# A change to a kernel

A Trainium2 kernel in raw Bass. Each change is traced through the code before it is run; then its result is given, and at the end why.

## The inputs

From the reference program:

~~~python
kernel_name = 'mk_decoder_preln_d1_seqx_r2_9cd521'
~~~

The reference program's inputs, by name, type and shape:

~~~text
x: float32 [2, 2048, 512]
ctx_1024: float32 [2, 77, 512]
mask_BxS2_ik0: int32 [2, 77]
L0_attn_Wq: float32 [1024, 512]
L0_attn_Wk: float32 [1024, 512]
L0_attn_Wv: float32 [1024, 512]
L0_attn_Wo: float32 [512, 1024]
L0_attn_rel_bias: float32 [32, 16]
L0_xattn_Wq: float32 [512, 512]
L0_xattn_bq: float32 [512]
L0_xattn_Wk: float32 [512, 512]
L0_xattn_bk: float32 [512]
L0_xattn_Wv: float32 [512, 512]
L0_xattn_bv: float32 [512]
L0_xattn_Wo: float32 [512, 512]
L0_xattn_bo: float32 [512]
L0_ffn_routing_token: float32 [512]
L0_ffn_gamma_light: float32 [512]
L0_ffn_w1_light: float32 [512, 256]
L0_ffn_b1_light: float32 [256]
L0_ffn_w2_light: float32 [256, 512]
L0_ffn_b2_light: float32 [512]
L0_ffn_gamma_heavy: float32 [512]
L0_ffn_w1_heavy: float32 [512, 2048]
L0_ffn_b1_heavy: float32 [2048]
L0_ffn_w2_heavy: float32 [2048, 512]
L0_ffn_b2_heavy: float32 [512]
~~~

## The kernel

This version passes the check below. Parts that the changes do not touch are left out, as marked.

~~~python
from contextlib import ExitStack
import concourse.bass as bass
from concourse import mybir
F32 = mybir.dt.float32
F32R = mybir.dt.float32r
I32 = mybir.dt.int32
U32 = mybir.dt.uint32
ALU = mybir.AluOpType
ACT = mybir.ActivationFunctionType
AX = mybir.AxisListType
P = 128
NB, S, D = 2, 2048, 512
H, DK = 16, 64
INNER = H * DK
KT = D // P
# ... lines 16 to 25 left out
RT = 512
# ... lines 27 to 36 left out
def segments(step):
    qb, kt = divmod(step, NT)
    near = near_columns(step)
    if near is None:
# ... lines 41 to 63 left out
def attention(nc, io, scr):
    with ExitStack() as c:
        def sb(name, shape, dt=F32):
            return c.enter_context(nc.sbuf_tensor(name, shape, dt))
# ... lines 68 to 101 left out
        x_in = c_q[:, 0:2 * D].rearrange("p (a d) -> p a d", d=D)
        xn = c_q[:, 2 * D:4 * D].rearrange("p (a d) -> p a d", d=D)
# ... lines 104 to 109 left out
        ps = c.enter_context(nc.psum_tensor("ps", [P, 8, 512], F32))
# ... lines 111 to 116 left out
        names = """const_ready consts_in bias_max bias_table bias_mm bias_stored wv_in wv_hi wv_lo stat
# ... lines 118 to 121 left out
            ctx_raw ctx near_tab held ctx_stored zeros lead""".split()
# ... lines 123 to 154 left out
        def _(pool):
# ... lines 156 to 171 left out
            def context(n, qb):
                pool.wait_ge(s["recip_in"], 64 * n + 32 * qb + 32)
                pool.wait_ge(s["ctx_raw"], 2 * n + qb + 1)
                pool.tensor_tensor(ctx_out[:], ctx_out[:], sums[:], ALU.mult).then_inc(s["ctx"], 1)
            def head(n, k, side):
                carry, own, nxt, prep = parts(n)
                if prep:
                    pool.wait_ge(s["w_hi"], n + 3)
                    pool.tensor_tensor(w_lo[:], w_in[:], w_hi[:].bitcast(F32), ALU.subtract).then_inc(s["w_split"], 1)
                if not own:
                    return
                for st in range(STEPS):
# ... lines 184 to 192 left out
                    if kt == 1:
                        past(pool, s["sum_out"], 2 * n + qb - 1)
                        pool.tensor_tensor(acc[:, qb, :], probs[:, (st - 1) % PT_RING, :], pr, ALU.add).then_inc(s["summed"], 2)
                    else:
                        pool.wait_ge(s["summed"], n * STEPS + st)
                        pool.tensor_tensor(acc[:, qb, :], acc[:, qb, :], pr, ALU.add).then_inc(s["summed"], 1)
# ... lines 199 to 201 left out
        def _(sp):
# ... lines 203 to 207 left out
            for n in s["xn_stored"] + s["vstored"]:
                sp.sem_inc(n, 1)
# ... lines 210 to 214 left out
            def norms(b, batch):
                for t in range(NT):
                    if b or t >= 2:
                        sp.wait_ge(s["xn"], b * NT + t - 1)
                    sp.dma_start(x_in[:, t % 2, :], x_rows[batch * NT + t]).then_inc(s["x_in"][t % 2], 16)
# ... lines 220 to 233 left out
            for q in range(BLOCKS):
                sp.sem_inc(s["xn_ready"][q], 32)
            def guard(m, side, half):
                sp.wait_ge(s["neg_ready"], 2 * m + half + 1)
                sp.sem_inc(s["held"], 1)
# ... lines 239 to 258 left out
            def divisors(n, qb):
# ... lines 260 to 264 left out
                sp.sem_inc(s["held"], 1)
# ... lines 266 to 276 left out
            def xn_block(tb, reload):
# ... lines 278 to 282 left out
                else:
                    sp.sem_inc(s["xn_ready"][tb], 32)
            def head(n, side, h_next=None, h_weights=None, reload=False):
# ... lines 286 to 292 left out
                if h_weights is not None:
# ... lines 294 to 301 left out
                if h_weights is not None:
# ... lines 303 to 305 left out
                if h_weights is not None:
# ... lines 307 to 310 left out
                if h_weights is not None:
# ... lines 312 to 334 left out
        def _(pe):
# ... lines 336 to 339 left out
            with pe.Fori(0, NB) as b:
# ... lines 341 to 348 left out
                def values(t):
# ... lines 350 to 353 left out
                    for half in range(2):
# ... lines 355 to 357 left out
                        for at, (k, i, j) in enumerate(TERMS):
                            mm = pe.matmul(ps[:, 2 + v % 4, :], xs[i][:, k, t * P:(t + 1) * P],
                                           (wv_hi, wv_lo)[j][:, k, half * 512:(half + 1) * 512],
                                           start=at == 0, stop=at == len(TERMS) - 1)
# ... lines 362 to 480 left out
        def _(act):
            act.wait_ge(s["bias_mm"], 1)
            act.wait_ge(s["bias_max"], 1)
            act.activation(rtab, ps[0:H, MX, :], ACT.Identity, bias=rconst[:, 2:3]).then_inc(s["bias_table"], 1)
            act.wait_ge(s["wv_in"], 16)
            act.copy(wv_hi, wv_in).then_inc(s["wv_hi"], 1)
            with act.Fori(0, NB) as b:
                def hi(t):
# ... lines 489 to 492 left out
                    act.copy(xn_hi[:, :, t * P:(t + 1) * P], ps[:, t % 2, :].rearrange("p (k n) -> p k n", k=KT)).then_inc(s["xhi"], 1)
                def vout(t):
                    g = b * NT + t
                    act.wait_ge(s["vstored"][t % 2], b * (8 * NT) + 16 * (t // 2) + 1)
                    for half in range(2):
                        act.wait_ge(s["vps"], 2 * g + half + 1)
                        act.copy(v_out[:, t % 2, half * 512:(half + 1) * 512], ps[:, 2 + (2 * t + half) % 4, :]).then_inc(s["vout"], 1)
# ... lines 500 to 503 left out
                for t in range(NT + 1):
                    if t < NT:
                        hi(t)
# ... lines 507 to 509 left out
            def split_w(m):
                act.wait_ge(s["w_in"], 16 * (m + 1))
                past(act, s["proj"], 4 * m)
                act.copy(w_hi[:], w_in[:]).then_inc(s["w_hi"], 1)
            def take_out(m, tb):
# ... lines 515 to 519 left out
                act.copy(c_q[0:64, cols].bitcast(F32R), ps[0:64, proj_bank(m, tb), :]).then_inc(s["q_hi"], 1)
            def keys_out(m, tb):
                bank = proj_bank(m, tb)
                act.copy(c_d[64:128, LOOKBACK + tb * 512:LOOKBACK + (tb + 1) * 512], ps[64:128, bank, :]).then_inc(s["k_own"], 1)
                act.copy(c_k[0:64, tb * 512:(tb + 1) * 512].bitcast(F32R), ps[64:128, bank, :]).then_inc(s["k_hi"], 1)
            def step_hi(m, tb):
                act.wait_ge(s["step"], 4 * m + tb + 1)
                act.copy(c_d[0:64, LOOKBACK + tb * 512:LOOKBACK + (tb + 1) * 512].bitcast(F32R), ps[0:64, proj_bank(m, tb), :]).then_inc(s["step_hi"], 1)
            def sums_out(n, qb):
                act.wait_ge(s["summ"], 2 * n + qb + 1)
                past(act, s["ctx"], 2 * n + qb)
                act.copy(sums[:, 0:QUARTER], ps[:, PB, 0:QUARTER]).then_inc(s["sum_out"], 1)
            def values_out(n, qb):
                act.wait_ge(s["pved"], n * STEPS + NT * (qb + 1))
                past(act, s["ctx_stored"], 32 * (2 * n + qb))
                act.copy(ctx_out[:], ps[:, PV, :]).then_inc(s["ctx_raw"], 1)
            def exp(n, k, side, st):
# ... lines 537 to 544 left out
                for a, z, which in segments(st):
                    if which == "near":
                        ins = act.activation(probs[:, st % PT_RING, a:z], near_s[:, st % 2, 0:z - a], ACT.Exp)
                    else:
                        bias = {"before": far_bias[:, side, 1:2], "after": far_bias[:, side, 0:1]}[which]
                        ins = act.activation(probs[:, st % PT_RING, a:z], sc[:, a:z], ACT.Exp, bias=bias)
# ... lines 551 to 593 left out
        def _(dve):
# ... lines 595 to 598 left out
            dve.tensor_scalar(rconst[:, 0:2], rb_t[:, FAR_AFTER:BUCKETS:BUCKETS // 2], rconst[:, 2:3], None, ALU.add).then_inc(s["bias_table"], 1)
            dve.wait_ge(s["wv_hi"], 1)
            dve.tensor_tensor(wv_lo, wv_in, wv_hi.bitcast(F32), ALU.subtract).then_inc(s["wv_lo"], 1)
            with dve.Fori(0, NB) as b:
                def stat(t):
# ... lines 604 to 607 left out
                    dve.sem_inc(s["held"], 1)
                    dve.bn_aggr(moments[:, t % 2, :], stats[:, t % 2, :]).then_inc(s["moment"], 1)
                    dve.wait_ge(s["moment"], g + 1)
                    dve.tensor_scalar(rstd[:, t % 2, 0:1], moments[:, t % 2, 1:2], EPS, None, ALU.add).then_inc(s["rstd1"], 1)
                def norm(t):
# ... lines 613 to 616 left out
                    dve.tensor_scalar(xn[:, t % 2, :], x_in[:, t % 2, :], moments[:, t % 2, 0:1], rstd[:, t % 2, 1:2],
                                      ALU.subtract, ALU.mult).then_inc(s["xn"], 1)
                def lo(t):
                    g = b * NT + t
                    dve.wait_ge(s["xhi"], g + 1)
                    dve.tensor_tensor(xn_lo[:, :, t * P:(t + 1) * P], ps[:, t % 2, :].rearrange("p (k n) -> p k n", k=KT),
                                      xn_hi[:, :, t * P:(t + 1) * P].bitcast(F32), ALU.subtract).then_inc(s["xlo"], 1)
# ... lines 624 to 626 left out
                for t in range(NT):
# ... lines 628 to 631 left out
                    lo(t)
# ... lines 633 to 635 left out
            def largest(n, side, g, pair):
                late, qt = max_tile(g)
                m = n + 1 if late else n
                at = NT * 2 * m + 2 * qt + pair
                dve.wait_ge(s["maxed"], at + 1)
# ... lines 641 to 647 left out
            def near(n, k, side, st):
# ... lines 649 to 655 left out
                dve.tensor_tensor(near_s[:, st % 2, 0:z - a], sc, near_bias[:, side, j0:j0 + z - a], ALU.add).then_inc(s["biased"], 1)
            def queries_low(m, tb):
                cols = slice(tb * 512, (tb + 1) * 512)
                dve.wait_ge(s["q_hi"], 4 * m + tb + 1)
                dve.tensor_tensor(c_q[64:128, cols].bitcast(F32R), ps[0:64, proj_bank(m, tb), :], c_q[0:64, cols], ALU.subtract).then_inc(s["q_lo"], 1)
            def step(m, tb):
# ... lines 662 to 664 left out
                dve.tensor_tensor(ps[0:64, bank, :], ps[64:128, bank, :], c_d[64:128, tb * 512:(tb + 1) * 512], ALU.subtract).then_inc(s["step"], 1)
            def step_lo(m, tb):
                cols = slice(tb * 512, (tb + 1) * 512)
                dve.wait_ge(s["step_hi"], 4 * m + tb + 1)
                dve.tensor_tensor(c_k[64:128, cols].bitcast(F32R), ps[0:64, proj_bank(m, tb), :], c_d[0:64, LOOKBACK + tb * 512:LOOKBACK + (tb + 1) * 512],
                                  ALU.subtract).then_inc(s["step_lo"], 1)
# ... lines 671 to 710 left out
                    if g == LAST_MAX and own:
                        guards(n, 1)
                    if g in RECIP_GROUPS:
                        qb = RECIP_GROUPS[g]
                        if own if qb == 0 else carry:
                            reciprocals(n if qb == 0 else n - 1, qb)
            heads(dve, head)
            reciprocals(NH - 1, 1)
    return all_of(s)
def all_of(s):
    return [x for v in s.values() for x in (v if isinstance(v, tuple) else (v,))]
TB = 4
NTILES = NB * NT
NBLK = NTILES // TB
CD, CL, CH, CK = 512, 77, 16, 32
CM = CD // P
HPT = P // CK
LIGHT = 256
LM = LIGHT // P
MASKED = -1e20
AGES = 4
def middle(nc, io, scr):
    with ExitStack() as c:
        def sb(name, shape, dt=F32):
            return c.enter_context(nc.sbuf_tensor("m_" + name, shape, dt))
        def sem(name):
            return nc.alloc_semaphore("m_" + name)
        wo = sb("wo", [P, INNER // P, D])
        wo_hi, wo_lo = (sb(n, [P, INNER // P, D], F32R) for n in ("wo_hi", "wo_lo"))
        ctx_hi, ctx_lo = (sb(n, [P, 2, INNER // P, P], F32R) for n in ("ctx_hi", "ctx_lo"))
        wq2, wk2, wv2, wo2 = (sb(n, [P, KT, CD]) for n in ("wq2", "wk2", "wv2", "wo2"))
        bq, bk = sb("bq", [P, CM]), sb("bk", [P, CM])
        bo, b2, route = (sb(n, [P, D]) for n in ("bo", "b2", "route"))
        bv = sb("bv", [CL, CD])
        enc = sb("enc", [P, NB, KT, CL])
        mask_i = sb("mask_i", [P, NB, CL], I32)
        keep, drop = sb("keep", [P, NB, CL]), sb("drop", [P, NB, CL])
        k2 = sb("k2", [P, NB, CM, HPT * CL])
# ... lines 749 to 770 stand in the diff
        ident = sb("ident", [P, P])
        ps = c.enter_context(nc.psum_tensor("m_ps", [P, 8, 512], F32))
# ... lines 773 to 779 stand in the diff
        block = c.enter_context(nc.Block())
        rows_in = io["x"].rearrange("b (t p) d -> (b t) p d", p=P)
        scr_ctx = scr["ctx"].rearrange("b h e s -> b (h e) s").rearrange("b (k p) (t s) -> b t p k s", p=P, s=P)
        scr_r3 = scr["r3"].rearrange("(j p) d -> j p d", p=P)
        scr_xb = scr["xb"].rearrange("(j p) d -> j p d", p=P)
        scr_t3 = scr["t3"].rearrange("a p k (j n) -> a j p k n", n=P)
        LOADS_KV = [(wk2, "wk2"), (wv2, "wv2"), (bk, "bk")]
        LOADS_1 = [(wo, "wo"), (wq2, "wq2"), (bq, "bq")]
        LOADS_2 = [(wo2, "wo2")]
        ROWS_1 = [(bo, "bo")]
        ROWS_2 = [(b2, "b2l"), (route, "route")]
        N_KV = 16 * (len(LOADS_KV) + 3)
        N_1 = 16 * (len(LOADS_1) + len(ROWS_1))
        N_2 = 16 * (len(LOADS_2) + len(ROWS_2))
        def known(count):
            return not isinstance(count, int) or count > 0
        def iterations(engine, iteration):
            for j in range(2 * TB):
                iteration(j, j % TB, lambda age, j=j: age <= j, True)
            with engine.Fori(2, NBLK - 1) as i:
                for a in range(TB):
                    iteration(i * TB + a, a, lambda age: True, True)
            for j in range(NTILES - TB, NTILES + AGES - 1):
                iteration(j, j % TB, lambda age, j=j: j - age < NTILES, j + 1 < NTILES)
        def loaded(j, a):
            return (j - a) * 8 + 16 * (a // 2 + 1)
        def stored_before(tile, a):
            return (tile - a % 2) * 8
        @block.sync
        def _(sp):
            for dst, name in LOADS_KV:
                sp.dma_start(dst[:], io[name]).then_inc(s["weights_kv"], 16)
            sp.dma_start(enc[:], io["enc"].rearrange("b p k c -> p b k c")).then_inc(s["weights_kv"], 16)
            sp.dma_start(mask_i[:], io["mask"].partition_broadcast(P)).then_inc(s["weights_kv"], 16)
            sp.dma_start(bv[:], io["bv"].partition_broadcast(CL)).then_inc(s["weights_kv"], 16)
            for t in range(2):
                sp.dma_start(ctx[:, t, :, :], scr_ctx[0, t]).then_inc(s["ctx_in"][t], 16)
                sp.dma_start(x[:, t, :], rows_in[t]).then_inc(s["x_in"][t], 16)
# ... lines 818 to 825 left out
            def iteration(j, a, here, more):
                side, other = a % 2, 1 - a % 2
                if here(0) and (not isinstance(j, int) or j + 2 < NTILES):
                    sp.wait_ge(s["ctx_lo"], j + 1)
                    sp.dma_start(ctx[:, side, :, :], scr_ctx[(j + 2) // NT, (j + 2) % NT]).then_inc(s["ctx_in"][side], 16)
                if here(3):
                    sp.wait_ge(s["r3"], j - 2)
                    sp.dma_start(scr_r3[j - 3], r3[:, other, :]).then_inc(s["r3_stored"][other], 16)
                    if a == 2:
                        sp.dma_start(scr["s"][(j - 6) // TB], sdot[:]).then_inc(s["s_stored"], 16)
                    sp.wait_ge(s["xb2"], j - 2)
                if more and (not isinstance(j, int) or j > 0):
                    sp.dma_start(x[:, (a + 1) % 4, :], rows_in[j + 1]).then_inc(s["x_in"][other], 16)
                if here(3):
                    sp.wait_ge(s["t3_lo"], j - 2)
                    sp.dma_start(scr_t3[0, j - 3], t3_hi[:, other, :, :].bitcast(F32)).then_inc(s["t3_stored"][other], 16)
                    sp.dma_start(scr_t3[1, j - 3], t3_lo[:, other, :, :].bitcast(F32)).then_inc(s["t3_stored"][other], 16)
                if here(2):
                    sp.wait_ge(s["xb2"], j - 1)
# ... lines 845 to 852 left out
        def _(pool):
            pool.memset(expo[:], -0.5)
            pool.memset(k2[:], 0.0).then_inc(s["zero"], 1)
# ... lines 856 to 860 left out
            for b in range(NB):
                pool.wait_ge(s["k2"], b + 1)
                for m in range(CM):
                    keys = k2[:, b, m, :].rearrange("p (h c) -> p h c", c=CL)
                    ins = pool.tensor_tensor(keys, keys, keep[:, b, :].unsqueeze(1).to_broadcast([P, HPT, CL]), ALU.mult)
                ins.then_inc(s["k2_kept"], 1)
# ... lines 867 to 869 left out
            def context_lo(j, a):
                pool.wait_ge(s["ctx_hi"], j + 1)
                pool.tensor_tensor(ctx_lo[:, a % 2, :, :], ctx[:, a % 2, :, :], ctx_hi[:, a % 2, :, :].bitcast(F32), ALU.subtract).then_inc(s["ctx_lo"], 1)
            def iteration(j, a, here, more):
                if here(3):
                    pool.wait_ge(s["sq1"], j - 2)
                    pool.tensor_tensor(sq[:, 1:2], sq[:, 1:2], expo[:], ALU.pow).then_inc(s["sq2"], 1)
                if more:
                    context_lo(j + 1, a + 1)
                if a == 2 and here(2):
                    pool.wait_ge(s["v2"], NB)
                    if known(j - 2):
                        pool.wait_ge(s["o2mm"], j - 2)
                        pool.sem_inc(s["held_pool"], 1)
                    pool.tensor_copy(v2_now[:], v2[:, (j - 2) // NT, :]).then_inc(s["v2_now"], 1)
                if here(0):
                    pool.wait_ge(s["ep1"], j + 1)
                    pool.tensor_tensor(rs[:, 0:1], rs[:, 0:1], expo[:], ALU.pow).then_inc(s["pw1"], 1)
                    pool.wait_ge(s["pw1"], j + 1)
                    if known(j):
                        pool.wait_ge(s["xn1"], j)
                    pool.sem_inc(s["held_pool"], 1)
                    pool.tensor_scalar(shift[:, 0:1], rs[:, 0:1], mom[:, 0, 0:1], -1.0, ALU.mult, ALU.mult).then_inc(s["sh1"], 1)
                    if known(j - 3):
                        pool.wait_ge(s["xb_stored"][a % 2], (j - a % 2) * 8 - 16)
                    pool.tensor_tensor(xb[:, a, :], x[:, a, :], bo[:], ALU.add).then_inc(s["xb1"], 1)
                if here(2):
                    pool.wait_ge(s["ep2"], j - 1)
                    pool.tensor_tensor(rs[:, 1:2], rs[:, 1:2], expo[:], ALU.pow).then_inc(s["pw2"], 1)
                    pool.wait_ge(s["pw2"], j - 1)
                    if known(j - 2):
                        pool.wait_ge(s["xn3"], j - 2)
                    pool.sem_inc(s["held_pool"], 1)
                    pool.tensor_scalar(shift[:, 1:2], rs[:, 1:2], mom[:, 1, 0:1], -1.0, ALU.mult, ALU.mult).then_inc(s["sh2"], 1)
                    pool.tensor_tensor(xb[:, (a + 2) % 4, :], x[:, (a + 2) % 4, :], b2[:], ALU.add).then_inc(s["xb2"], 1)
            context_lo(0, 0)
            iterations(pool, iteration)
        @block.tensor
        def _(pe):
            pe.wait_ge(s["weights_kv"], N_KV)
            pe.wait_ge(s["const"], 1)
            for b in range(NB):
                if b:
                    pe.wait_ge(s["k2"], b)
                for m in range(CM):
                    for k in range(KT):
                        mm = pe.matmul(ps[:, m, 0:CL], wk2[:, k, m * P:(m + 1) * P], enc[:, b, k, :], start=k == 0, stop=k == KT - 1)
                mm.then_inc(s["k2mm"], 1)
                if b:
                    pe.wait_ge(s["v2"], b)
                for k in range(KT):
# ... lines 921 to 927 stand in the diff
                    pe.wait_ge(s["p"], j - 1)
                for m in (2 * pair, 2 * pair + 1):
                    if m == 0 and known(j - 3):
                        pe.wait_ge(s["t3_lo"], j - 3)
                    if m == 1 and known(j - 2):
                        pe.wait_ge(s["x2"], j - 2)
                    if m >= 2:
                        pe.wait_ge(s["pt"], (j - 2) * CM + m - 1)
                    for hh in range(HPT):
                        mm = pe.transpose(ps[0:CL, TP + m % 2, hh * P:(hh + 1) * P], e[:, a % 2, m * HPT + hh, :], ident[:])
# ... lines 938 to 944 stand in the diff
                for m in (2 * pair, 2 * pair + 1):
# ... lines 946 to 952 stand in the diff
                if here(0):
                    pe.wait_ge(s["ctx_lo"], j + 1)
                    if not here(1):
                        pe.wait_ge(s["wo_lo"], 1)
                    if known(j):
                        pe.wait_ge(s["x1"], j)
                    terms = [(k, part, w) for k in range(INNER // P) for part, w in ((ctx_hi, wo_hi), (ctx_hi, wo_lo), (ctx_lo, wo_hi))]
                    for at, (k, part, w) in enumerate(terms):
                        mm = pe.matmul(ps[:, WO, :], part[:, a % 2, k, :], w[:, k, :], start=at == 0, stop=at == len(terms) - 1)
                    mm.then_inc(s["wo"], 1)
                for pair in range(CM // 2):
                    if here(2):
                        probs_turned(j, a, pair)
                    if here(1):
                        energies(j, a, pair)
                if here(2):
                    pe.wait_ge(s["pt"], (j - 1) * CM)
                    pe.wait_ge(s["v2_now"], (j - 2 - (a - 2) % 4) // 4 + 1)
                    if known(j - 2):
                        pe.wait_ge(s["o2_lo"], j - 2)
                    for m in range(CM):
                        for hh in range(HPT):
                            h = m * HPT + hh
                            mm = pe.matmul(ps[CK * hh:CK * hh + CK, PV, m * P:(m + 1) * P], v2_now[:, h * CK:(h + 1) * CK], pt[:, h, :],
                                           start=True, stop=True)
                    mm.then_inc(s["o2mm"], 1)
                if here(3):
                    pe.wait_ge(s["r3"], j - 2)
                    if known(j - 3):
                        pe.wait_ge(s["t3_lo"], j - 3)
                    for k in range(KT):
                        mm = pe.transpose(ps[:, ROWS, k * P:(k + 1) * P], r3[:, 1 - a % 2, k * P:(k + 1) * P], ident[:])
                    mm.then_inc(s["rt"], 1)
# ... lines 986 to 992 stand in the diff
                if here(2):
                    pe.wait_ge(s["o2_hi"], j - 1)
                    if not here(3):
                        pe.wait_ge(s["wo2_lo"], 1)
                    terms = [(k, part, w) for part, w in ((o2_hi, wo2_hi), (o2_hi, wo2_lo), (o2_lo, wo2_hi)) for k in range(CM)]
                    for at, (k, part, w) in enumerate(terms):
                        if at == 2 * CM:
                            pe.wait_ge(s["o2_lo"], j - 1)
                        mm = pe.matmul(ps[:, WO2, :], part[:, k, :], w[:, k, :], start=at == 0, stop=at == len(terms) - 1)
                    mm.then_inc(s["w2mm"], 1)
                if here(0):
                    pe.wait_ge(s["turned1"], j + 1)
                    for m in range(CM):
                        for k in range(KT):
                            mm = pe.matmul(ps[:, Q2, m * P:(m + 1) * P], wq2[:, k, m * P:(m + 1) * P], turned1[:, k, :], start=k == 0, stop=k == KT - 1)
                    mm.then_inc(s["q2mm"], 1)
            iterations(pe, iteration)
        @block.scalar
        def _(act):
            act.wait_ge(s["weights_kv"], N_KV)
            act.wait_ge(s["zero"], 1)
            for b in range(NB):
                act.wait_ge(s["k2mm"], b + 1)
                for m in range(CM):
                    for hh in range(HPT):
                        r = slice(CK * hh, CK * hh + CK)
                        ins = act.activation(k2[r, b, m, hh * CL:(hh + 1) * CL], ps[r, m, 0:CL], ACT.Identity, bias=bk[r, m:m + 1])
# ... lines 1020 to 1025 stand in the diff
                for m in (2 * pair, 2 * pair + 1):
                    act.wait_ge(s["tp"], (j - 2) * CM + m + 1)
                    if m == 0 and known(j - 2):
                        act.wait_ge(s["o2mm"], j - 2)
                    act.copy(pt[:, HPT * m:HPT * (m + 1), :], ps[0:CL, TP + m % 2, :].rearrange("p (k n) -> p k n", n=P)).then_inc(s["pt"], 1)
            def context_hi(j, a):
                act.wait_ge(s["ctx_in"][a % 2], (j - a) * 8 + 16 * (a // 2 + 1))
                if known(j - 1):
                    act.wait_ge(s["wo"], j - 1)
                act.copy(ctx_hi[:, a % 2, :, :], ctx[:, a % 2, :, :]).then_inc(s["ctx_hi"], 1)
            def iteration(j, a, here, more):
                if here(3):
                    act.wait_ge(s["sh2"], j - 2)
                    if known(j - 4):
                        act.wait_ge(s["r3"], j - 4)
                    act.activation(xn3[:, 1 - a % 2, :], x[:, (a + 1) % 4, :], ACT.Identity, bias=shift[:, 1:2], scale=rs[:, 1:2]).then_inc(s["xn3"], 1)
                    act.wait_ge(s["xn3"], j - 2)
# ... lines 1043 to 1049 stand in the diff
                    probs_out(j, 0)
                    probs_out(j, 1)
                if here(0):
# ... lines 1053 to 1059 stand in the diff
                        act.wait_ge(s["w2mm"], j - 2)
                    act.copy(o2_hi[:], ps[:, PV, :].rearrange("p (m n) -> p m n", n=P)).then_inc(s["o2_hi"], 1)
                if here(3):
                    act.wait_ge(s["rt"], j - 2)
                    if known(j - 4):
                        act.wait_ge(s["t3_stored"][1 - a % 2], 2 * stored_before(j - 3, a + 1))
                    act.copy(t3_hi[:, 1 - a % 2, :, :], ps[:, ROWS, :].rearrange("p (k n) -> p k n", n=P)).then_inc(s["t3_hi"], 1)
                if here(0):
# ... lines 1068 to 1074 stand in the diff
                    act.activation(et, et, ACT.Exp, scale=CK ** -0.5).then_inc(s["ex"], 1)
                if here(0):
                    act.wait_ge(s["q2mm"], j + 1)
# ... lines 1078 to 1084 stand in the diff
        def _(dve):
            dve.wait_ge(s["weights_kv"], N_KV)
            dve.tensor_scalar(keep[:], mask_i[:], 0.0, None, ALU.not_equal).then_inc(s["mask1"], 1)
            dve.wait_ge(s["mask1"], 1)
            dve.tensor_scalar(drop[:], keep[:], -MASKED, MASKED, ALU.mult, ALU.add).then_inc(s["mask1"], 1)
            for b in range(NB):
                dve.wait_ge(s["v2mm"], b + 1)
# ... lines 1092 to 1097 stand in the diff
                st, mo, ep = (("st1", "mo1", "ep1"), ("st2", "mo2", "ep2"))[side]
                dve.bn_stats(stats[:, side, :], x[:, ring, :]).then_inc(s[st], 1)
                dve.wait_ge(s[st], count)
                if known(count - 1):
                    dve.wait_ge(s[("xn1", "xn3")[side]], count - 1)
                dve.sem_inc(s["held"], 1)
                dve.bn_aggr(mom[:, side, :], stats[:, side, :]).then_inc(s[mo], 1)
                dve.wait_ge(s[mo], count)
                dve.tensor_scalar(rs[:, side:side + 1], mom[:, side, 1:2], EPS, None, ALU.add).then_inc(s[ep], 1)
            def iteration(j, a, here, more):
                et = e[:, 1 - a % 2, :, :]
                out, ring_3 = 1 - a % 2, (a + 1) % 4
                if here(3):
                    dve.wait_ge(s["xn3"], j - 2)
                    if known(j - 3):
# ... lines 1113 to 1122 stand in the diff
                    dve.tensor_tensor(x[:, a, :], ps[:, WO, :], x[:, a, :], ALU.add).then_inc(s["x1"], 1)
                    dve.wait_ge(s["x1"], j + 1)
                    moments(a, 0, j + 1)
                if here(3):
                    dve.wait_ge(s["sq2"], j - 2)
                    if known(j - 4):
                        dve.wait_ge(s["r3_stored"][out], stored_before(j - 3, a + 1))
                    dve.tensor_scalar(r3[:, out, :], xn3[:, out, :], sq[:, 1:2], float(D) ** 0.5, ALU.mult, ALU.mult).then_inc(s["r3"], 1)
                if here(1):
                    dve.wait_ge(s["emm"], j)
                    if known(j - 2):
                        dve.wait_ge(s["tp"], (j - 2) * CM)
                    masked = drop[:, (j - 1) // NT, :].unsqueeze(1).to_broadcast([P, CH, CL])
                    dve.tensor_tensor(et, scores_ps.rearrange("p (h c) -> p h c", c=CL), masked, ALU.add).then_inc(s["e1"], 1)
                    dve.wait_ge(s["e1"], j)
                if here(2):
                    dve.wait_ge(s["o2_hi"], j - 1)
                    if known(j - 2):
                        dve.wait_ge(s["w2mm"], j - 2)
                    dve.tensor_tensor(o2_lo[:], ps[:, PV, :].rearrange("p (m n) -> p m n", n=P), o2_hi[:].bitcast(F32), ALU.subtract).then_inc(s["o2_lo"], 1)
                if here(1):
                    dve.tensor_reduce(mx[:], et, AX.X, ALU.max).then_inc(s["mx"], 1)
                    dve.wait_ge(s["mx"], j)
                    dve.tensor_tensor(et, et, mx[:].unsqueeze(2).to_broadcast([P, CH, CL]), ALU.subtract).then_inc(s["e2"], 1)
                if here(3):
                    dve.wait_ge(s["t3_hi"], j - 2)
                    dve.tensor_tensor(t3_lo[:, out, :, :], ps[:, ROWS, :].rearrange("p (k n) -> p k n", n=P),
                                      t3_hi[:, out, :, :].bitcast(F32), ALU.subtract).then_inc(s["t3_lo"], 1)
                if here(2):
                    ring = (a + 2) % 4
                    dve.wait_ge(s["w2mm"], j - 1)
                    dve.wait_ge(s["xb1"], j - 1)
                    dve.tensor_tensor(x[:, ring, :], ps[:, WO2, :], xb[:, ring, :], ALU.add).then_inc(s["x2"], 1)
                    dve.wait_ge(s["x2"], j - 1)
                    moments(ring, 1, j - 1)
                if here(1):
                    dve.wait_ge(s["ex"], j)
                    dve.tensor_reduce(sm[:], et, AX.X, ALU.add).then_inc(s["sm"], 1)
                    dve.wait_ge(s["sm"], j)
                    dve.reciprocal(sm[:], sm[:]).then_inc(s["rc"], 1)
                    dve.wait_ge(s["rc"], j)
                    dve.tensor_tensor(et, et, sm[:].unsqueeze(2).to_broadcast([P, CH, CL]), ALU.mult).then_inc(s["p"], 1)
# ... lines 1165 to 1168 left out
HT = NUM_HEAVY // P
N_ITERS, K_ROUTE, ROUTE_EPS = 50, 8.0, 0.1
LOWEST_EXP = -87.33654
LEVEL_BITS, LEVELS = 6, 5
# ... lines 1173 to 1175 left out
HIDDEN = [(ch, m, at) for ch in range(NCHUNK) for m in range(LM) for at in range(len(HIDDEN_TERMS))]
# ... lines 1177 to 1183 left out
def hidden_done(i):
    last = len(HIDDEN_TERMS) - 1
    return [ch * LM + m for ch, m, at in hidden_of(i) if at == last]
# ... lines 1187 to 1192 left out
def routed(nc, io, scr, out, index):
    with ExitStack() as c:
        def sb(name, shape, dt=F32):
            return c.enter_context(nc.sbuf_tensor("r_" + name, shape, dt))
# ... lines 1197 to 1199 left out
        w2 = sb("w2", [P, HM, D])
        hidden = w2[:, :, :].rearrange("p (m a) d -> p m (a d)", m=LM)
        gamma, b1 = sb("gamma", [P, KT]), sb("b1", [P, HM])
        b2 = sb("b2", [P, D])
# ... lines 1204 to 1210 left out
        dif, ex = sb("dif", [P, NB, NT]), sb("ex", [P, NB, NT])
# ... lines 1212 to 1227 left out
        r3 = sb("r3", [P, NB, HT, D])
        y = sb("y", [P, NB, HT, D])
# ... lines 1230 to 1235 left out
        wl2 = sb("wl2", [P, LM, D])
# ... lines 1237 to 1239 left out
        ps = c.enter_context(nc.psum_tensor("r_ps", [P, 8, 512], F32))
        s = {n: sem(n) for n in """weights const zero s_in m1 m2 m3 gam low dif ex mm total logs neg_a arg kept sc1 sc score w
# ... lines 1242 to 1289 left out
        def _(pool):
# ... lines 1291 to 1299 left out
            for k in range(KT):
                ins = pool.tensor_scalar(wl1[:, k, :], wl1[:, k, :], gamma_l[:, k:k + 1], None, ALU.mult)
# ... lines 1302 to 1305 left out
            pool.tensor_tensor(wl1_lo[:], wl1, wl1_hi[:].bitcast(F32), ALU.subtract).then_inc(s["wl1_lo"], 1)
            for b in range(NB):
                pool.wait_ge(s["index"], b + 1)
                for t in range(HT):
                    pool.indirect_dma_start(r3[:, b, t, :], None, scr["r3"], bass.IndirectOffsetOnAxis(index[b][t][:, 0:1], 0)).then_inc(s["gathered"][b], 16)
# ... lines 1311 to 1321 left out
        def _(pe):
            pe.wait_ge(s["const"], 1)
            def hidden_mm(ch, m, at):
                q = ch * LM + m
                if at == 0:
# ... lines 1327 to 1332 left out
                k, part, w = HIDDEN_TERMS[at]
                mm = pe.matmul(ps[:, 1 + q % 3, :], (wl1_hi, wl1_lo)[w][:, k, m * P:(m + 1) * P], t3[:, ch % 2, part, k, :],
                               start=at == 0, stop=at == len(HIDDEN_TERMS) - 1)
                if at == len(HIDDEN_TERMS) - 1:
# ... lines 1337 to 1344 left out
            for i in range(N_ITERS):
                pe.wait_ge(s["ex"], i + 1)
                pe.matmul(ps[:, 0, 0:NB * NT], ones[:], ex[:].rearrange("p b t -> p (b t)"), start=True, stop=True).then_inc(s["mm"], 1)
                for ch, m, at in hidden_of(i):
                    hidden_mm(ch, m, at)
# ... lines 1350 to 1387 left out
            for b in range(NB):
                for t in range(HT):
# ... lines 1390 to 1397 left out
                    for k in range(KT):
                        mm = pe.transpose(ps[:, t % 2, k * P:(k + 1) * P], r3[:, b, t, k * P:(k + 1) * P], ident[:])
# ... lines 1400 to 1415 left out
        def _(act):
            act.preload_act_table_set("natural_log_exp_and_others")
            for i in range(N_ITERS):
                act.wait_ge(s["dif"], i + 1)
                act.activation(ex[:], dif[:], ACT.Exp, scale=1.0 / ROUTE_EPS).then_inc(s["ex"], 1)
                act.wait_ge(s["total"], i + 1)
                act.activation(logs[:], total[:], ACT.Ln, scale=1.0 / K_ROUTE).then_inc(s["logs"], 1)
                if i == GELU_AFTER:
                    act.wait_ge(s["light_in"], N_LIGHT)
                    for q in range(NCHUNK * LM):
                        part = hidden[:, q % LM, q // LM * TOKENS:(q // LM + 1) * TOKENS]
                        act.wait_ge(s["hidden"], q + 1)
                        act.activation(part, part, ACT.Gelu, bias=bl1[:, q % LM:q % LM + 1]).then_inc(s["gelu_l"], 1)
            act.wait_ge(s["arg"], 1)
            act.activation(ex[:], dif[:], ACT.Exp, scale=1.0 / ROUTE_EPS).then_inc(s["sc1"], 1)
            act.wait_ge(s["bc"], 1)
            act.copy(rows[:], ps[:, 4:8, :].rearrange("p a n -> p (a n)")).then_inc(s["bcr"], 1)
            act.wait_ge(s["weights"], N_LOADS)
            for b in range(NB):
                for t in range(HT):
                    act.wait_ge(s["tr"], HT * b + t + 1)
                    act.copy(turned[:, :, t * P:(t + 1) * P], ps[:, t % 2, :].rearrange("p (k n) -> p k n", k=KT)).then_inc(s["trt"], 1)
# ... lines 1438 to 1440 left out
                for m in range(HM):
                    act.wait_ge(s["gmm"], HM * b + m + 1)
                    act.activation(gelu[:, m, :], ps[:, 2 + m % 4, :], ACT.Gelu, bias=b1[:, m:m + 1]).then_inc(s["g"], 1)
        @block.vector
        def _(dve):
# ... lines 1446 to 1458 left out
            def light_out(j):
# ... lines 1460 to 1463 left out
                dve.tensor_tensor(light[:, j % 4, :], ps[:, 4 + j % 4, :], xb[:, j % 4, :], ALU.add).then_inc(s["light"], 1)
            for i in range(N_ITERS):
                dve.tensor_tensor(low[:], s_max[:], neg_a[:].unsqueeze(2).to_broadcast([P, NB, NT + 1]), ALU.min).then_inc(s["low"], 1)
                dve.wait_ge(s["low"], i + 1)
                dve.tensor_tensor(dif[:], low[:, :, 0:NT], spread(low[:, :, NT]), ALU.subtract).then_inc(s["dif"], 1)
# ... lines 1469 to 1473 left out
                dve.tensor_reduce(total[:], ps[:, 0, 0:NB * NT].rearrange("p (b t) -> p b t", b=NB), AX.X, ALU.add).then_inc(s["total"], 1)
                dve.wait_ge(s["logs"], i + 1)
                dve.scalar_tensor_tensor(neg_a[:], logs[:], ROUTE_EPS, low[:, :, NT], ALU.mult, ALU.add).then_inc(s["neg_a"], 1)
                dve.wait_ge(s["neg_a"], i + 1)
            dve.tensor_tensor(low[:, :, 0:NT], s_max[:, :, 0:NT], spread(neg_a[:]), ALU.subtract).then_inc(s["kept"], 1)
# ... lines 1479 to 1484 left out
            dve.tensor_tensor(score[:], ex[:], kept[:], ALU.mult).then_inc(s["score"], 1)
# ... lines 1486 to 1488 left out
            dve.tensor_scalar(weight[:], score[:], -1.0, 1.0, ALU.mult, ALU.add).then_inc(s["w"], 1)
            dve.wait_ge(s["w"], 1)
            dve.wait_ge(s["weights"], N_LOADS)
            dve.tensor_tensor(what[:, :, :, 1], score[:], weight[:], ALU.add)
            for b in range(NB):
                dve.tensor_scalar(what[:, b, :, 0], tokens[:], float(b * S), None, ALU.add)
            for lv in range(LEVELS):
                shift = LEVEL_BITS * (LEVELS - 1 - lv)
# ... lines 1497 to 1500 left out
                dve.tensor_scalar(hits[:], rows[:], level[:].bitcast(F32), 0.0, ALU.is_ge, ALU.add,
                                  accum_out=count[:]).then_inc(s["cnt"], 1)
# ... lines 1503 to 1507 left out
                dve.tensor_scalar(found[:], ps[:, 0, 0:1], 1.0, -1.0, ALU.mult, ALU.add).then_inc(s["f1"], 1)
                dve.wait_ge(s["f1"], lv + 1)
                dve.tensor_scalar(level[:], found[:], shift, None, ALU.logical_shift_left).then_inc(s["f2"], 1)
# ... lines 1511 to 1526 left out
            dve.tensor_reduce(need[:], tot(1), AX.X, ALU.add).then_inc(s["r1"], 1)
            for b in range(NB):
                ins = dve.tensor_tensor_scan(run[:, b, :], ps[:, 2, b * NT:(b + 1) * NT], zeros[:, b, :], 0.0, ALU.add, ALU.add)
            ins.then_inc(s["r1"], 1)
            dve.wait_ge(s["r1"], 2)
            dve.tensor_tensor(place[:], run[:], tot(2), ALU.subtract).then_inc(s["r2"], 1)
            dve.wait_ge(s["r2"], 1)
            dve.tensor_tensor(run[:], place[:], tot(3), ALU.add).then_inc(s["r2"], 1)
            dve.wait_ge(s["r2"], 2)
            dve.tensor_tensor(place[:], run[:], spread(need[:]), ALU.add).then_inc(s["r3s"], 1)
# ... lines 1537 to 1539 left out
            dve.tensor_tensor(place[:], run[:], tie[:], ALU.mult).then_inc(s["r3s"], 1)
            dve.wait_ge(s["r3s"], 3)
            dve.tensor_tensor(pick[:], place[:], over[:], ALU.add).then_inc(s["sel"], 1)
            dve.wait_ge(s["sel"], 1)
            dve.wait_ge(s["mm2"], 1)
            for b in range(NB):
                ins = dve.tensor_tensor_scan(run[:, b, :], ps[:, 4, b * NT:(b + 1) * NT], zeros[:, b, :], 1.0, ALU.add, ALU.add)
            ins.then_inc(s["p1"], 1)
            dve.wait_ge(s["p1"], 1)
            dve.tensor_tensor(place[:], run[:], tot(4), ALU.subtract).then_inc(s["p1"], 1)
            dve.wait_ge(s["p1"], 2)
            dve.tensor_tensor(run[:], place[:], tot(5), ALU.add).then_inc(s["p1"], 1)
            dve.wait_ge(s["p1"], 3)
            dve.tensor_tensor(place[:], run[:], pick[:], ALU.mult).then_inc(s["p2"], 1)
            dve.wait_ge(s["p2"], 1)
            dve.tensor_scalar(run[:], place[:], -1.0, None, ALU.add).then_inc(s["place"], 1)
# ... lines 1556 to 1570 left out
            for k in range(KT):
                ins = dve.tensor_scalar(w1[:, k, :], w1[:, k, :], gamma[:, k:k + 1], None, ALU.mult)
            ins.then_inc(s["gam"], 1)
            for b in range(NB):
                dve.wait_ge(s["y_in"][b], 16 * HT)
                for t in range(HT):
                    g = HT * b + t + 1
                    dve.wait_ge(s["ymm"], g)
                    dve.tensor_tensor(r3[:, b, t, :], ps[:, (6 + t) % 8, :], b2[:], ALU.add).then_inc(s["y1"], 1)
                    dve.wait_ge(s["y1"], g)
                    dve.scalar_tensor_tensor(y[:, b, t, :], r3[:, b, t, :], picked[:, b, t, 1:2], y[:, b, t, :], ALU.mult, ALU.add).then_inc(s["y"], 1)
# ... lines 1582 to 1584 left out
def program(nc, io, out):
    scr = {}
    index = [[nc.alloc_sbuf_tensor(f"index{b}{t}", [P, 1], I32) for t in range(HT)] for b in range(NB)]
    rt = nc.dram_tensor("scr_rtab", (H, RT), F32, kind="Internal")
    scr["rtab_h"] = rt
    scr["rtab"] = rt.ap()
    scr["rconst"] = nc.dram_tensor("scr_rconst", (H, 4), F32, kind="Internal").ap()
    scr["near"] = nc.dram_tensor("scr_near", (H, P, NEAR), F32, kind="Internal").ap()
    scr["v"] = nc.dram_tensor("scr_v", (NB, H, P, NT, DK), F32, kind="Internal").ap()
    scr["xn"] = nc.dram_tensor("scr_xn", (2, P, KT, S), F32, kind="Internal").ap()
    scr["ctx"] = nc.dram_tensor("scr_ctx", (NB, H, DK, S), F32, kind="Internal").ap()
    scr["inv"] = nc.dram_tensor("scr_inv", (QBLK, QW), F32, kind="Internal").ap()
    scr["neg"] = nc.dram_tensor("scr_neg", (QBLK, QW), F32, kind="Internal").ap()
    clear(nc, attention(nc, io, scr))
    scr["t3"] = nc.dram_tensor("scr_t3", (2, P, KT, NB * S), F32, kind="Internal").ap()
    scr["xb"] = nc.dram_tensor("scr_xb", (NB * S, D), F32, kind="Internal").ap()
    scr["r3"] = nc.dram_tensor("scr_r3", (NB * S, D), F32, kind="Internal").ap()
    scr["s"] = nc.dram_tensor("scr_s", (NBLK, P, TB), F32, kind="Internal").ap()
    clear(nc, middle(nc, io, scr))
    routed(nc, io, scr, out, index)
def kernel(**inputs):
# ... lines 1606 to 1613 left out
    arrays = {
# ... lines 1615 to 1620 left out
        "wo": tiles(a["L0_attn_Wo"].T),
        "wq2": tiles(a["L0_xattn_Wq"].T), "wk2": tiles(a["L0_xattn_Wk"].T),
        "wv2": tiles(a["L0_xattn_Wv"].T), "wo2": tiles(a["L0_xattn_Wo"].T),
        "bq": columns(a["L0_xattn_bq"]), "bk": columns(a["L0_xattn_bk"]),
        "bv": a["L0_xattn_bv"], "bo": a["L0_xattn_bo"],
        "enc": a["ctx_1024"].transpose(0, 2, 1).reshape(NB, KT, P, CL).transpose(0, 2, 1, 3),
        "mask": a["mask_BxS2_ik0"],
        "route": a["L0_ffn_routing_token"],
# ... lines 1629 to 1645 left out
    out = nc.dram_tensor("out_0", (NB, S, D), F32, kind="ExternalOutput").ap()
# ... lines 1647 to 1663 left out
~~~

## The check

Each version is built for the chip and then run in the instruction-level simulator with its race detector on. The run must end, and the outputs must be finite and agree with the reference within bounds. A version can fail by a data race, a semaphore race, a deadlock, NaN or inf, wrong values, a read of memory that it has not written, or a refusal by the build. The simulator fills memory that was never written with NaN and refuses most reads of bytes that still belong to an earlier tile.

## Change 1, to the kernel above

~~~diff
--- before.py
+++ after.py
@@ -749,22 +749,22 @@
         v2 = sb("v2", [CL, NB, CD])
         v2_now = sb("v2_now", [CL, CD])
         ctx = sb("ctx", [P, 2, INNER // P, P])
+        k2_hi, k2_lo = (sb(n, [P, NB, CM, HPT * CL], F32R) for n in ("k2_hi", "k2_lo"))
         x = sb("x", [P, 4, D])
         xb = wo[:, 0:4, :]
-        xn1, xn3 = sb("xn1", [P, D]), sb("xn3", [P, 2, D])
-        r3 = sb("r3", [P, 2, D])
-        turned1 = sb("turned1", [P, KT, P])
+        xn1, turned1 = wo[:, 4, :], wo[:, 5, :].rearrange("p (k n) -> p k n", n=P)
+        junk, junk_v = wo[:, 6, :], wo[:, 7, :]
+        xn3, r3 = wk2[:, 0:2, :], wk2[:, 2:4, :]
+        pt = wv2[0:CL, :, :].rearrange("p a (h n) -> p (a h) n", n=P)
         t3_hi, t3_lo = (sb(n, [P, 2, KT, P], F32R) for n in ("t3_hi", "t3_lo"))
-        q2 = sb("q2", [P, CM, P])
+        q2_hi, q2_lo = (sb(n, [P, CM, P], F32R) for n in ("q2_hi", "q2_lo"))
         e = sb("e", [P, 2, CH, CL])
-        pt = sb("pt", [CL, CH, P])
         o2_hi, o2_lo = (sb(n, [P, CM, P], F32R) for n in ("o2_hi", "o2_lo"))
         wo2_hi, wo2_lo = (sb(n, [P, KT, CD], F32R) for n in ("wo2_hi", "wo2_lo"))
         stats = sb("stats", [P, 2, 6])
         mom = sb("mom", [P, 2, 2])
         rs, shift = sb("rs", [P, 2]), sb("shift", [P, 2])
         sq = sb("sq", [P, 2])
-        junk, junk_v = sb("junk", [P, D]), sb("junk_v", [P, D])
         sdot = sb("sdot", [P, TB])
         mx, sm = sb("mx", [P, CH]), sb("sm", [P, CH])
         expo = sb("expo", [P, 1])
@@ -773,7 +773,7 @@
         scores_ps = ps[:, 0:3, :].rearrange("p a n -> p (a n)")[:, 0:CH * CL]
         TP, WO, PV, TURN, WO2, Q2, ROWS = 3, 5, 6, 7, 4, 7, 3
         s = {n: sem(n) for n in """const weights_kv weights_1 weights_2 k2mm k2 k2_kept v2mm v2 v2_now wo x1 xb1 st1 mo1 ep1 pw1 xn1 tr1
-            turned1 q2mm q2 emm e1 mx e2 ex sm rc p tp pt o2mm o2_hi o2_lo w2mm x2 xb2 sh1 sh2 wo2_hi wo2_lo st2 mo2 ep2 pw2 xn3 ss sq1 sq2 dot r3 rt t3_hi t3_lo
+            turned1 q2mm q2 emm e1 mx e2 ex sm rc p tp pt o2mm o2_hi o2_lo w2mm x2 xb2 sh1 sh2 k2_hi k2_lo q2_lo wo2_hi wo2_lo st2 mo2 ep2 pw2 xn3 ss sq1 sq2 dot r3 rt t3_hi t3_lo
             wo_hi wo_lo ctx_hi ctx_lo mask1 zero held held_pool s_stored""".split()}
         for n in ("ctx_in", "x_in", "xb_stored", "r3_stored", "t3_stored"):
             s[n] = (sem(n + "0"), sem(n + "1"))
@@ -921,7 +921,7 @@
                     mm = pe.matmul(ps[0:CL, 4, :], enc[:, b, k, :], wv2[:, k, :], start=k == 0, stop=k == KT - 1)
                 mm.then_inc(s["v2mm"], 1)
             pe.wait_ge(s["weights_1"], N_1)
-            pe.wait_ge(s["k2_kept"], NB)
+            pe.wait_ge(s["k2_lo"], 1)
             pe.wait_ge(s["v2"], NB)
             def probs_turned(j, a, pair):
                 if pair == 0:
@@ -938,7 +938,7 @@
                     mm.then_inc(s["tp"], 1)
             def energies(j, a, pair):
                 if pair == 0:
-                    pe.wait_ge(s["q2"], j * CM)
+                    pe.wait_ge(s["q2_lo"], j * CM)
                     if known(j - 1):
                         pe.wait_ge(s["e1"], j - 1)
                 batch = (j - 1) // NT
@@ -946,7 +946,9 @@
                     at, end = m * HPT * CL, (m + 1) * HPT * CL
                     cuts = [at] + [n for n in (512, 1024) if at < n < end] + [end]
                     for lo, hi in zip(cuts, cuts[1:]):
-                        mm = pe.matmul(scores_ps[:, lo:hi], q2[:, m, :], k2[:, batch, m, lo - at:hi - at], start=True, stop=True)
+                        for q, k in ((q2_hi, k2_hi), (q2_hi, k2_lo), (q2_lo, k2_hi)):
+                            mm = pe.matmul(scores_ps[:, lo:hi], q[:, m, :], k[:, batch, m, lo - at:hi - at],
+                                           start=k is k2_hi and q is q2_hi, stop=q is q2_lo)
                 if pair == CM // 2 - 1:
                     mm.then_inc(s["emm"], 1)
             def iteration(j, a, here, more):
@@ -986,7 +988,7 @@
                 if here(0):
                     pe.wait_ge(s["xn1"], j + 1)
                     if known(j):
-                        pe.wait_ge(s["q2"], j * CM)
+                        pe.wait_ge(s["q2_lo"], j * CM)
                     for k in range(KT):
                         mm = pe.transpose(ps[:, TURN, k * P:(k + 1) * P], xn1[:, k * P:(k + 1) * P], ident[:])
                     mm.then_inc(s["tr1"], 1)
@@ -1020,6 +1022,8 @@
                 ins.then_inc(s["k2"], 1)
             act.wait_ge(s["weights_1"], N_1)
             act.copy(wo_hi[:], wo[:]).then_inc(s["wo_hi"], 1)
+            act.wait_ge(s["k2_kept"], NB)
+            act.copy(k2_hi[:], k2[:]).then_inc(s["k2_hi"], 1)
             act.wait_ge(s["weights_2"], N_2)
             act.copy(wo2_hi[:], wo2[:]).then_inc(s["wo2_hi"], 1)
             def probs_out(j, pair):
@@ -1043,7 +1047,7 @@
                     if known(j - 3):
                         act.wait_ge(s["ss"], j - 3)
                         act.wait_ge(s["sq1"], j - 3)
-                    act.activation(junk[:], xn3[:, 1 - a % 2, :], ACT.Square, accum_out=sq[:, 0:1]).then_inc(s["ss"], 1)
+                    act.activation(junk, xn3[:, 1 - a % 2, :], ACT.Square, accum_out=sq[:, 0:1]).then_inc(s["ss"], 1)
                 if more:
                     context_hi(j + 1, a + 1)
                 if here(2):
@@ -1053,7 +1057,7 @@
                     act.wait_ge(s["sh1"], j + 1)
                     if known(j):
                         act.wait_ge(s["tr1"], j)
-                    act.activation(xn1[:], x[:, a, :], ACT.Identity, bias=shift[:, 0:1], scale=rs[:, 0:1]).then_inc(s["xn1"], 1)
+                    act.activation(xn1, x[:, a, :], ACT.Identity, bias=shift[:, 0:1], scale=rs[:, 0:1]).then_inc(s["xn1"], 1)
                 if here(2):
                     act.wait_ge(s["o2mm"], j - 1)
                     if known(j - 2):
@@ -1068,7 +1072,7 @@
                     act.wait_ge(s["tr1"], j + 1)
                     if known(j):
                         act.wait_ge(s["q2mm"], j)
-                    act.copy(turned1[:], ps[:, TURN, :].rearrange("p (k n) -> p k n", n=P)).then_inc(s["turned1"], 1)
+                    act.copy(turned1, ps[:, TURN, :].rearrange("p (k n) -> p k n", n=P)).then_inc(s["turned1"], 1)
                 if here(1):
                     act.wait_ge(s["e2"], j)
                     et = e[:, 1 - a % 2, :, :]
@@ -1078,7 +1082,7 @@
                     if known(j):
                         act.wait_ge(s["emm"], j)
                     for m in range(CM):
-                        act.activation(q2[:, m, :], ps[:, Q2, m * P:(m + 1) * P], ACT.Identity, bias=bq[:, m:m + 1]).then_inc(s["q2"], 1)
+                        act.activation(q2_hi[:, m, :], ps[:, Q2, m * P:(m + 1) * P], ACT.Identity, bias=bq[:, m:m + 1]).then_inc(s["q2"], 1)
             context_hi(0, 0)
             iterations(act, iteration)
         @block.vector
@@ -1092,6 +1096,8 @@
                 dve.tensor_tensor(v2[:, b, :], ps[0:CL, 4, :], bv[:], ALU.add).then_inc(s["v2"], 1)
             dve.wait_ge(s["wo_hi"], 1)
             dve.tensor_tensor(wo_lo[:], wo[:], wo_hi[:].bitcast(F32), ALU.subtract).then_inc(s["wo_lo"], 1)
+            dve.wait_ge(s["k2_hi"], 1)
+            dve.tensor_tensor(k2_lo[:], k2[:], k2_hi[:].bitcast(F32), ALU.subtract).then_inc(s["k2_lo"], 1)
             dve.wait_ge(s["wo2_hi"], 1)
             dve.tensor_tensor(wo2_lo[:], wo2[:], wo2_hi[:].bitcast(F32), ALU.subtract).then_inc(s["wo2_lo"], 1)
             def moments(ring, side, count):
@@ -1113,10 +1119,17 @@
                         dve.wait_ge(s["dot"], j - 3)
                         if ring_3 == 0:
                             dve.wait_ge(s["s_stored"], (j - 3) * (16 // TB))
-                    dve.tensor_tensor_reduce(junk_v[:], xn3[:, out, :], route[:], 1.0, 0.0, ALU.mult, ALU.add,
+                    dve.tensor_tensor_reduce(junk_v, xn3[:, out, :], route[:], 1.0, 0.0, ALU.mult, ALU.add,
                                              sdot[:, ring_3:ring_3 + 1]).then_inc(s["dot"], 1)
                     dve.wait_ge(s["ss"], j - 2)
                     dve.tensor_scalar(sq[:, 1:2], sq[:, 0:1], 1e-24, None, ALU.max).then_inc(s["sq1"], 1)
+                if here(1):
+                    if known(j - 1):
+                        dve.wait_ge(s["emm"], j - 1)
+                    for m in range(CM):
+                        dve.wait_ge(s["q2"], (j - 1) * CM + m + 1)
+                        dve.scalar_tensor_tensor(q2_lo[:, m, :], ps[:, Q2, m * P:(m + 1) * P], bq[:, m:m + 1], q2_hi[:, m, :].bitcast(F32),
+                                                 ALU.add, ALU.subtract).then_inc(s["q2_lo"], 1)
                 if here(0):
                     dve.wait_ge(s["wo"], j + 1)
                     dve.wait_ge(s["x_in"][a % 2], loaded(j, a))
~~~

### Trace

1. Hunks in order.
 - SBUF: adds `k2_hi, k2_lo` (F32R, [128,2,4,308]) and `q2_hi, q2_lo` in place of `q2`. `xn1`, `turned1`, `junk`, `junk_v` become `wo[:, 4..7]`. `xn3`, `r3` become halves of `wk2`. `pt` becomes a view of `wv2[0:CL]`.
 - Semaphores `k2_hi`, `k2_lo`, `q2_lo` are new.
 - PE: the start wait moves from `k2_kept` to `k2_lo`, the energies wait moves to `q2_lo`, there are three matmuls per cut, and the TURN guard moves to `q2_lo`.
 - ACT: adds the `k2_hi` copy, drops `[:]` on the views, and `q2` now goes to `q2_hi`.
 - DVE: adds `k2_lo`, and a `q2_lo` block under `here(1)` that reads bank 7.

2. Space. Added: 2·2464·4 = 19712 bytes for the k2 pair, plus 2048 for the second q2 tile. Removed: xn1 2048, xn3 4096, r3 4096, turned1 2048, pt 8192, junk pair 4096, together 24576. The tally shrinks by 2816 bytes per partition.

3. Shapes of the views. `wo` is [128,8,512], so index 7 exists and slot 5 splits to [128,4,128]. `wk2` is [128,4,512], so 0:2 and 2:4 give [128,2,512]. `wv2[0:77]` with `(a h)` gives 4·4 = 16 heads of 128 columns, contiguous, which matches `pt[:, h, :]`.

4. Is `wo` still being read when slots 4 to 7 are first written? The readers are ACT `wo_hi` and DVE `wo_lo`. The first `xn1` write waits `sh1 >= 1`. Pool gives that after `ep1`, DVE gives `ep1` after `x1`, which waits `wo >= 1`, and PE issues that only after `pe.wait_ge(s["wo_lo"], 1)`. `turned1` follows `tr1`, which follows `xn1`. `junk` and `junk_v` are first written at j=3, behind `xn3`. The `wo_lo` wait closes all four.

5. `wk2` and `wv2`. Their readers are the PE matmuls of the prologue. ACT waits `k2mm` up to 2 before it leaves its prologue, so `xn3` at j=3 is later. `r3` is written by DVE after `sq2`, which descends from `xn3`. `pt` is written after `tp >= 1`, a count that PE gives after the v2 matmuls, and the Trainium skill's TensorE page states that MATMULs complete in program order. Nothing reloads either tensor in `middle`.

6. Preparation of `k2_hi`/`k2_lo`. ACT waits `k2_kept` for NB, and Pool raises it on the last multiply of each batch. The whole tensor was zeroed by `pool.memset(k2[:], 0.0)`, so no byte is unwritten. DVE waits `k2_hi`, then PE waits `k2_lo`. Is there a cycle? Pool's `k2_kept` needs `k2` (ACT) and the mask from DVE's start; neither needs `k2_lo`. DVE's order wo_lo, k2_lo, wo2_lo matches ACT's order wo_hi, k2_hi, wo2_hi. No cycle.

7. Matmul groups. Cuts over columns 0..1232: m=0 gives 0-308; m=1 gives 308-512 and 512-616; m=2 gives 616-924; m=3 gives 924-1024 and 1024-1232. Each stays within one bank, with even lengths. For each cut, hi·hi has start, hi·lo has neither flag, and lo·hi has stop. Could a later start in the same bank break an earlier group? It clears bits, not data, and the earlier three matmuls have already been issued and are never extended. Values hold.

8. The `q2_lo` instruction. `scalar_tensor_tensor` computes (ps + bq) - q2_hi: one PSUM input, one SBUF input, a [P,1] scalar, and an SBUF F32R output. All start at partition 0. `bq` is in LOADS_1; ACT waited N_1 before `wo_hi`, and DVE waited `wo_hi`. The operands are legal and written.

9. Counts by hand.
 - j=1: DVE skips the emm wait and waits q2 at 1,2,3,4; q2_lo reaches 4. PE energies wait `1*CM` = 4, and the TURN transposes wait 4.
 - j=10: DVE waits emm >= 9 (tile 8 done), then q2 at 37..40, and q2_lo reaches 40. ACT's overwrite of `q2_hi` waits emm >= 10, which follows PE's wait for q2_lo at 40.
 - j=32: `here(1)` holds and q2 is waited up to 128, the final count. At j=33 it is false on DVE and PE alike.

 Every reuse of `q2_hi`, `q2_lo` and bank 7 by PE is covered.

10. Deadlock at iteration j. DVE needs q2 of tile j-1, the last ACT work of iteration j-1. That needs q2mm = j, the last PE work of iteration j-1, whose DVE needs (`o2_lo`, `p`, `e2`) are of iteration j-1 or earlier. PE's energies j need only DVE's early block j, which precedes `x1`. DVE's `x1` needs wo = j+1, which PE issues before its energies. The chain goes forward.

11. Bank 7 between ACT and DVE. At m=0, DVE waits only the first q2 increment, while ACT goes on to read columns 128.. of the same bank. Are those two reads ordered?
 - For j>=3, DVE first waits `xn3 >= j-2`, which ACT raises in iteration j after all four q2 activations of iteration j-1. ACT is strict FIFO, so the reads are ordered.
 - For j=1 no such wait runs. DVE can read columns 0-127 as ACT reads 128-255, and j=2 is open likewise.

 The skill's PSUM page says a ScalarE read with a VectorE read of one bank and quadrant collides on silicon. This exposure is real by that rule. No byte is written by either, so it is no conflict in the memory sense, and the printed lines do not show whether the detector counts read against read.

12. Remaining neighbours. The new DVE block changes no PSUM. `e1` still waits emm >= j. Renamed uses in the printed lines are complete: `junk`, `junk_v`, `xn1` and `turned1` are used as views, and no `q2` tensor read remains.

13. Weighing. Space, aliasing, counts, flags and operand rules all close. The riskiest new overlay is `xn1`/`turned1` on `wo`, closed by `pe.wait_ge(s["wo_lo"], 1)`. The one open point is the read-read overlap in bank 7 at j=1 and j=2, which would make it a bank conflict if the check flags two reads. The forecast is a pass, with that conflict as the leading alternative.

Verdict before the run: it passes the check (chance of passing: 66 in 100).

### Result

The version failed with a data race.

~~~text
PsumBankConflict: PSUM bank conflict (core 0): DVE READ(m_ps) and the earlier Activation READ(m_ps) both use PSUM bank 7, partitions 0-31, and nothing orders them: the earlier instruction is Activation instruction #2701 and engine DVE is only synchronized with Activation instructions through #2698.
Prior Instruction I-12079 : ACT Activation out=[dt.float32r@m_q2_hi_set+384:[[512, 128], [1, 128]]] in=[dt.float32@m_ps_set+3968:[[4096, 128], [1, 128]], dt.float32@m_bq_set+3:[[4, 128], [1, 1]], 1, 0] func=ActivationFunctionType.Identity  update:S[m_q2]++1
Current Instruction I-12788 : DVE TensorScalarPtr wait:S[m_q2]>=1 out=[dt.float32r@m_q2_lo_set:[[512, 128], [1, 128]]] in=[dt.float32@m_ps_set+3584:[[4096, 128], [1, 128]], dt.float32@m_bq_set:[[4, 128], [1, 1]], dt.float32@m_q2_hi_set:[[512, 128], [1, 128]]] op0=AluOpType.add reverse0=False op1=AluOpType.subtract reverse1=False apply_transpose=False is_tensor_scalar_addr=False is_scalar_tensor_tensor=True is_tensor_tensor_scan=False negate_second_output=False  update:S[m_q2_lo]++1
~~~

## Trying a fix

Step 11 found this: DVE's `q2_lo` read of bank 7 waits `m_q2` >= 1, which covers Activation through #2698, while #2701 reads column 384, the fourth slice. The repair must put all four Activation reads before DVE's first, by waiting for tile j-1's full count, `j * CM`.

~~~diff
--- before.py
+++ after.py
@@ -1127,6 +1127,6 @@
                     if known(j - 1):
                         dve.wait_ge(s["emm"], j - 1)
+                    dve.wait_ge(s["q2"], j * CM)
                     for m in range(CM):
-                        dve.wait_ge(s["q2"], (j - 1) * CM + m + 1)
                         dve.scalar_tensor_tensor(q2_lo[:, m, :], ps[:, Q2, m * P:(m + 1) * P], bq[:, m:m + 1], q2_hi[:, m, :].bitcast(F32),
                                                  ALU.add, ALU.subtract).then_inc(s["q2_lo"], 1)
~~~

At j=1 the wait is for 4, so all of Activation's reads of bank 7 end before DVE's first. Activation's next read there follows `tr1`, whose transposes wait for `q2_lo`. The awaited increments belong to iteration j-1, and the next ones wait for `emm` >= j, so neither a deadlock nor a semaphore race arises. Space is unchanged. The remaining risk is a fault in the overlays that this conflict hid; a pass is likely. Chance of passing: 88 in 100.

The patched version passed the check.

The pass confirms that the full count orders the two engines' reads of bank 7; the patched version was not run on a chip. The patch cures the fault and keeps the whole split into `q2_hi` and `q2_lo`. It gives up only the overlap of DVE's first slices with ACT's later ones at j=1 and j=2; from j=3 the `xn3` wait had already ruled that overlap out.

## Why change 1 failed

The Trainium skill's PSUM page gives the deciding rule: no two engines in one bank and quadrant at once, reads against reads included, and different columns do not separate them. By that page, reads that overlap on a chip raise error 1004 and mostly get wrong data; that was not run. Before the change only ACT read the Q2 result in bank 7, so no DVE read there needed ordering.

The trace in hindsight. Step 11 found the pair and cited the right rule, then weakened it: "No byte is written by either, so it is no conflict in the memory sense". It left open whether the check counts two reads, and step 13 ranked an unclosed fault below a pass. The rule names reads against reads, so a fail was the better forecast.

Step 11's other claims hold: for j>=3 the `xn3` wait comes after the previous iteration's `q2` activations on ACT's FIFO. At j=2 the gap is open too, and the patched version's wait for 8 closes it.

Step 10 says that PE's energies "need only DVE's early block j". They also wait for `e1` at j-1, and `probs_turned` before them waits for `p` at j-1. Both come from earlier DVE work, so its conclusion stands.

To carry over. When a change adds an access to a PSUM bank by TensorE, ScalarE or VectorE, check that every access of the other two engines to that bank and quadrant, read or write, is ordered before it or after it, not just the access that makes the data it reads. Two reads in different columns still collide.
